# A change to a kernel

A Trainium2 kernel in raw Bass. Each change is traced through the code before it is run; then its result is given, and at the end why.

## The inputs

From the reference program:

~~~python
kernel_name = 'mk_cond_seq_d4_seqx_r4_98c09a'
~~~

The reference program's inputs, by name, type and shape:

~~~text
x: float32 [2, 1024, 256]
cond_1024: float32 [2, 256]
L0_cond_attention_weights: float32 [256, 16]
L0_cond_temperature: float32 [1, 1, 16]
L0_cond_values: float32 [256, 16, 64]
L0_cond_operator: float32 [1024, 256]
L0_cond_ff1: float32 [512, 256]
L0_cond_ff1_bias: float32 [1, 1, 256]
L0_cond_ff2: float32 [256, 256]
L0_cond_ff2_bias: float32 [1, 1, 256]
L0_cond_ln_gamma: float32 [256]
L0_cond_ln_beta: float32 [256]
L1_cond_norm1_w: float32 [256]
L1_cond_film1_w: float32 [256, 512]
L1_cond_film1_b: float32 [512]
L1_cond_q_w: float32 [256, 256]
L1_cond_q_b: float32 [256]
L1_cond_k_w: float32 [256, 256]
L1_cond_k_b: float32 [256]
L1_cond_v_w: float32 [256, 256]
L1_cond_v_b: float32 [256]
L1_cond_proj_w: float32 [256, 256]
L1_cond_proj_b: float32 [256]
L1_cond_norm2_w: float32 [256]
L1_cond_film2_w: float32 [256, 512]
L1_cond_film2_b: float32 [512]
L1_cond_mlp_w1: float32 [256, 1024]
L1_cond_mlp_b1: float32 [1024]
L1_cond_mlp_w2: float32 [1024, 256]
L1_cond_mlp_b2: float32 [256]
L2_cond_ln_g: float32 [256]
L2_cond_ln_b: float32 [256]
L2_cond_Wg: float32 [256, 256]
L2_cond_bg: float32 [256]
L2_cond_Wb: float32 [256, 256]
L2_cond_bb: float32 [256]
L2_cond_Wqkv: float32 [768, 256]
L2_cond_bqkv: float32 [768]
L2_cond_Wp: float32 [256, 256]
L2_cond_bp: float32 [256]
L2_cond_W1: float32 [1024, 256]
L2_cond_b1: float32 [1024]
L2_cond_W2: float32 [256, 1024]
L2_cond_b2: float32 [256]
L3_cond_W_ada: float32 [256, 256]
L3_cond_b_ada: float32 [256]
L3_cond_ln1_g: float32 [256]
L3_cond_ln1_b: float32 [256]
L3_cond_Wqkv: float32 [3072, 256]
L3_cond_qn_g: float32 [64]
L3_cond_qn_b: float32 [64]
L3_cond_kn_g: float32 [64]
L3_cond_kn_b: float32 [64]
L3_cond_Wout: float32 [256, 1024]
L3_cond_mlp_g: float32 [256]
L3_cond_mlp_b: float32 [256]
L3_cond_Wgate: float32 [8, 256]
L3_cond_fc1s: float32 [8, 1024, 256]
L3_cond_b1s: float32 [8, 1024]
L3_cond_fc2s: float32 [8, 256, 1024]
L3_cond_b2s: float32 [8, 256]
~~~

## The kernel

This version passes the check below. Parts that the changes do not touch are left out, as marked.

~~~python
from contextlib import ExitStack
import concourse.bass as bass
from concourse import mybir
F32 = mybir.dt.float32
BF16 = mybir.dt.bfloat16
F32R = mybir.dt.float32r
U32 = mybir.dt.uint32
ALU = mybir.AluOpType
ACT = mybir.ActivationFunctionType
AX = mybir.AxisListType
P = 128
B, S, D = 2, 1024, 256
T = B * S // P
TB = S // P
KF = D // P
C = 512
NC = B * S // C
TC = C // P
H = 16
# ... lines 20 to 232 left out
def layer0(nc, sems, g, x, w, w1, w2, w3, nt):
    EPS_ATT, EPS_LN = 1e-30, 1e-6
    FT = H * 64 // P
    with Stage(nc, sems, "l0") as s:
# ... lines 237 to 252 left out
        hmax, nmax, nbias = s.sb("half_max", [H, 2 * B]), s.sb("nmax", [H, B]), s.sb("nbias", [H, B])
# ... lines 254 to 258 left out
        oT = s.sb("oT", [P, KF, C])
# ... lines 260 to 267 left out
        bank = [s.ps(f"bank{i}") for i in range(8)]
# ... lines 269 to 310 left out
        def _(pool):
# ... lines 312 to 338 left out
            def finish(c):
                for t in range(c * TC, (c + 1) * TC):
                    pool.wait_ge(lnd, t + 1)
                    pool.tensor_tensor(X[:, t, :], X[:, t, :], gam[:, :], ALU.mult).then_inc(gained, 1)
                    pool.wait_ge(gained, t + 1)
                    pool.tensor_tensor(X[:, t, :], X[:, t, :], bet[:, :], ALU.add).then_inc(shifted, 1)
# ... lines 345 to 375 left out
        def _(act):
            for c in range(NC):
                act.wait_ge(xturned, (c + 1) * KF)
                act.activation(xT[:, 1, c * C:(c + 1) * C], bank[3 + c % 2 * 2][:, :], ACT.Copy).then_inc(xcopied_a, 1)
            act.wait_ge(vload, 16)
            for k in range(KF):
                act.activation(val[0][:, k, :], val32[:, k, :], ACT.Copy).then_inc(whi, 1)
            def csum_hi(c):
# ... lines 384 to 386 left out
                for k in range(KF):
                    act.activation(cp[0][:, k, :], csum[:, k, c * C:(c + 1) * C], ACT.Copy).then_inc(chi, 1)
            act.wait_ge(awl, 32)
            csum_hi(0)
            for b in range(B):
                act.wait_ge(attmax, b + 1)
                for c in range(S // C):
                    act.activation(att[:, b * S + c * C:b * S + (c + 1) * C], scores[b * 2 + c][0:H, :], ACT.Exp,
                                   bias=nbias[:, b:b + 1], scale=temp[:, 0:1]).then_inc(attexp, 1)
                if b == 0:
                    act.wait_ge(sel_m, 2)
                    act.activation(sel[:, :, :], self32, ACT.Copy).then_inc(selr, 1)
            def at_hi(n):
# ... lines 400 to 402 left out
                act.activation(ap[0][:, n % 3, :], aT[:, n % 2, :], ACT.Copy).then_inc(ahi, 1)
            act.wait_ge(rload, 16)
            for h in range(2):
                act.activation(op[0][:, h * FT // 2:(h + 1) * FT // 2, :], op32[:, h * FT // 2:(h + 1) * FT // 2, :],
                               ACT.Copy).then_inc(whi, 1)
            act.wait_ge(wload, NW)
            act.activation(ff1o[0][:, :, :], ff1[:, KF:2 * KF, :], ACT.Copy).then_inc(whi, 1)
            for c in range(NC):
                for j in range(FT):
# ... lines 412 to 415 left out
                    act.activation(rb[:, n % 2, :], bank[n % 2][:, :], ACT.Copy).then_inc(rbc, 1)
# ... lines 417 to 430 left out
                for m in range(KF):
                    act.activation(oT[:, m, :], bank[4 + m][:, :], ACT.Identity, bias=vec[:, m, b:b + 1]).then_inc(opc, 1)
                    act.activation(oTp[0][:, m, :], bank[4 + m][:, :], ACT.Identity, bias=vec[:, m, b:b + 1]).then_inc(opc, 1)
                for m in range(KF):
                    act.wait_ge(f1s, c * KF + m + 1)
                    act.activation(r1[:, m, :], bank[6 + m][:, :], ACT.Relu, bias=b1[:, m:m + 1]).then_inc(f1c, 1)
# ... lines 437 to 439 left out
        def _(pe):
# ... lines 441 to 450 left out
            def score(c):
# ... lines 452 to 546 left out
        def _(dve):
# ... lines 548 to 564 left out
            def maxima(b):
# ... lines 566 to 569 left out
                dve.tensor_tensor(nbias[:, b:b + 1], nmax[:, b:b + 1], temp[:, :], ALU.mult).then_inc(attmax, 1)
# ... lines 571 to 581 left out
            def rows(c, i):
# ... lines 583 to 586 left out
                step(dve.reciprocal(den[:, c % 2, dc], den[:, c % 2, dc]))
# ... lines 588 to 610 left out
            def layernorm_stats(c):
# ... lines 612 to 618 left out
                dve.reciprocal(rstd[:, ts], rstd[:, ts]).then_inc(stats, 1)
# ... lines 620 to 624 left out
            for c in range(NC):
                for j in range(FT):
# ... lines 627 to 647 left out
                    if c == NC - 1 and j in (2, 5):
                        dve.wait_ge(shifted, (1 if j == 2 else 2) * TC)
                        nt.dve_stats(dve, 0 if j == 2 else 1)
                    if c == NC - 1 and j == 6:
                        nt.dve_norm(dve, 0)
# ... lines 653 to 655 left out
                for m in range(KF):
                    dve.tensor_tensor(oTp[1][:, m, :], oT[:, m, :], oTp[0][:, m, :].bitcast(F32), ALU.subtract).then_inc(ohi, 1)
# ... lines 658 to 667 left out
class NormTurn:
    def __init__(self, s, X, gain, shift, ident, banks, eps, mean=True, bufs=2, name="norm"):
# ... lines 670 to 675 left out
        self.chain, self.inverse, self.root = s.sem(f"{name}_chain"), s.sem(f"{name}_inverse"), s.sem(f"{name}_root")
# ... lines 677 to 684 left out
    def dve_stats(self, dve, c):
        ts = slice(c * TC, (c + 1) * TC)
        for t in range(c * TC, (c + 1) * TC):
            dve.bn_stats(self.st[:, t, :], self.X[:, t, :]).then_inc(self.chain, 1)
        for i, t in enumerate(range(c * TC, (c + 1) * TC)):
            dve.wait_ge(self.chain, self.steps + i + 1)
            dve.bn_aggr(self.mv[:, t, :], self.st[:, t, :]).then_inc(self.chain, 1)
        self.steps += 2 * TC
        dve.wait_ge(self.chain, self.steps)
        if self.mean:
            self.step(dve, dve.tensor_scalar(self.rstd[:, ts], self.mv[:, ts, 1], self.eps, None, ALU.add))
        else:
            self.step(dve, dve.tensor_tensor(self.sq[:, ts], self.mv[:, ts, 0], self.mv[:, ts, 0], ALU.mult))
            self.step(dve, dve.scalar_tensor_tensor(self.rstd[:, ts], self.mv[:, ts, 1], self.eps, self.sq[:, ts],
                                                    ALU.add, ALU.add))
        dve.reciprocal(self.rstd[:, ts], self.rstd[:, ts]).then_inc(self.inverse, 1)
    def act_root(self, act, c):
        act.wait_ge(self.inverse, c + 1)
        ts = slice(c * TC, (c + 1) * TC)
        act.activation(self.rstd[:, ts], self.rstd[:, ts], ACT.Sqrt).then_inc(self.root, 1)
    def dve_norm(self, dve, c):
        dve.wait_ge(self.root, c + 1)
        if c >= 2:
            dve.wait_ge(self.turned, (c - 1) * KF)
        for t in range(TC):
            tt = c * TC + t
            slot = self.slot(c, t)
            if self.mean:
                ins = dve.tensor_scalar(slot, self.X[:, tt, :], self.mv[:, tt, 0:1], self.rstd[:, tt:tt + 1],
                                        ALU.subtract, ALU.mult)
            else:
                ins = dve.tensor_scalar(slot, self.X[:, tt, :], self.rstd[:, tt:tt + 1], None, ALU.mult)
        ins.then_inc(self.normed, 1)
# ... lines 718 to 726 left out
    def act_scale(self, act, c):
        b = c * C // S
        for kf in range(KF):
            act.wait_ge(self.turned, c * KF + kf + 1)
            act.activation(self.out[:, c % self.bufs, kf, :], self.banks[kf][:, :], ACT.Identity,
                           bias=self.shift[:, kf, b:b + 1], scale=self.gain[:, kf, b:b + 1]).then_inc(self.ready, 1)
    def wait_ready(self, eng, c):
        eng.wait_ge(self.ready, (c + 1) * KF)
class CarriedNorm(NormTurn):
    FIRST, SMALL = slice(0, TC * D), 3840
    def __init__(self, sems, carry, X, eps, mean, name):
# ... lines 738 to 743 left out
        self.chain, self.inverse, self.root, self.normed, self.turned, self.ready = (sems.sem(f"{name}_{n}") for n in (
            "chain", "inverse", "root", "normed", "turned", "ready"))
# ... lines 746 to 757 left out
def layer1_qkv(nc, sems, g, w, norm):
    with Stage(nc, sems, "l1qkv") as s:
# ... lines 760 to 766 left out
        bank = [s.ps(f"bank{i}") for i in range(8)]
        nt = norm.attach(s, g["gain"][:, 0], g["shift"][:, 0], g["ident"], bank[0:2])
        chain0, inverse0, root0, gained0, done0 = (s.sem(f"l0_{n}") for n in ("chain", "inverse", "root", "gained", "done"))
# ... lines 770 to 781 left out
        def _(act):
# ... lines 783 to 785 left out
            nt.act_root(act, 2)
            act.wait_ge(loaded, 48)
            act.activation(bqs[:, :], bq[:, :], ACT.Copy, scale=SC).then_inc(scaled, 1)
            act.wait_ge(scaled, 1)
            def qk(c):
                for n, (bias, sc) in enumerate(((bqs, SC), (bk, 1.0))):
                    for m in range(KF):
# ... lines 793 to 795 left out
                        act.activation(full[:, n * KF + m, :], bank[2 + n * KF + m][:, :], ACT.Identity,
                                       bias=bias[:, m:m + 1], scale=sc).then_inc(qkc, 1)
            for c in range(NC):
# ... lines 799 to 802 left out
                if c == 1:
                    nt.act_root(act, 3)
# ... lines 805 to 830 left out
        def _(dve):
            last = T - TC
            nt.dve_norm(dve, 1)
# ... lines 834 to 841 left out
            dve.reciprocal(rstd[:, :], rstd[:, :]).then_inc(inverse0, 1)
            nt.dve_stats(dve, 2)
# ... lines 844 to 865 left out
            for c in range(NC):
                if c + 2 < NC:
                    nt.dve_norm(dve, c + 2)
                values(c)
                if c == 0:
                    dve.wait_ge(done0, TC)
                    nt.dve_stats(dve, 3)
# ... lines 873 to 884 left out
def layer1_attention(nc, sems, g, w, nt):
    with Stage(nc, sems, "l1att") as s:
        X, qp, kp, vp, ident = g["X"], g["qp"], g["kp"], g["vp"], g["ident"]
        wp, bp = s.sb("wp", [P, KF, D]), g["l1_bp"]
        prob = s.sb("prob", [P, 2, S])
        pT = [s.sb(f"pT_{n}", [P, 2, TB, C], F32R) for n in ("hi", "lo")]
        oT = g["l1_oT"]
        nmax, total, inv = (s.sb(n, [P, T]) for n in ("nmax", "total", "inv"))
        score = [s.ps(f"score{i}", (P, S)) for i in range(2)]
        ring = [s.ps(f"ring{i}") for i in range(2)]
        ob = [s.ps(f"out{i}") for i in range(KF)]
        (loaded, xbs, scores, maxes, exps, filled, his, emptied, outs, outc, inverse) = (s.sem(n) for n in (
            "loaded", "bias_added", "scores", "maxes", "exps", "ring_filled", "turned_hi", "ring_emptied", "out_sum",
            "out_copied", "inverse"))
        ahead = s.sem("mlp_weights")
        block = s.block()
        def place(part, t, half):
            return pT[part][:, t // TC % 2, half * TC:(half + 1) * TC, (t % TC) * P:(t % TC + 1) * P]
        @block.sync
        def _(sp):
            sp.dma_start(wp[:, :, :], w["pw"].rearrange("(k p) n -> p k n", p=P)).then_inc(loaded, 16)
            sp.dma_start(bp[:, :], rows(w["pb"])).then_inc(loaded, 16)
            sp.dma_start(g["l1_w1first"], w["w1"].rearrange("(k p) n -> p k n", p=P)[:, :, 0:C]).then_inc(ahead, 16)
            sp.wait_ge(ahead, 16)
        @block.gpsimd
        def _(pool):
            pool.wait_ge(loaded, 32)
            for t in range(T):
                pool.tensor_tensor(X[:, t, :], X[:, t, :], bp[:, :], ALU.add).then_inc(xbs, 1)
        @block.tensor
        def _(pe):
            use = [0]
            def turn(t):
                pe.wait_ge(exps, t + 1)
                for half in range(2):
                    if use[0] >= 2:
                        pe.wait_ge(emptied, use[0] - 1)
                    for i in range(TC):
                        mm = pe.transpose(ring[use[0] % 2][:, i * P:(i + 1) * P],
                                          prob[:, t % 2, (half * TC + i) * P:(half * TC + i + 1) * P], ident[:, :])
                    mm.then_inc(filled, 1)
# ... lines 926 to 932 stand in the diff
                    for k in range(TB):
                        for i, (x, y) in enumerate(PASSES):
                            mm = pe.matmul(ob[m][:, :], vp[x][:, b * TB + k, m * P:(m + 1) * P], pT[y][:, gr % 2, k, :],
                                           start=k == 0 and i == 0, stop=k == TB - 1 and i == 2)
                    mm.then_inc(outs, 1)
            def project(gr):
                pe.wait_ge(outc, (gr + 1) * KF)
                if gr == 0:
                    pe.wait_ge(loaded, 32)
                for half in range(2):
                    pe.wait_ge(emptied, use[0] - 1)
                    for i in range(2):
                        for m in range(KF):
                            tk = half * 2 + i
                            mm = pe.matmul(ring[use[0] % 2][:, i * D:(i + 1) * D], oT[:, m, tk * P:(tk + 1) * P],
# ... lines 948 to 954 stand in the diff
                        pe.wait_ge(exps, t - 1)
                    for c in range(S // C):
                        for kf in range(KF):
                            for i, (x, y) in enumerate(PASSES):
                                mm = pe.matmul(score[t % 2][:, c * C:(c + 1) * C], qp[x][:, kf, t * P:(t + 1) * P],
# ... lines 960 to 970 stand in the diff
            def empty(t):
                for half in range(2):
                    dve.wait_ge(his, 2 * t + half + 1)
                    dve.tensor_tensor(place(1, t, half), ring[use[0] % 2][:, :].rearrange("p (k q) -> p k q", k=TC),
                                      place(0, t, half).bitcast(F32), ALU.subtract).then_inc(emptied, 1)
                    use[0] += 1
            def residual(gr):
                if gr == 0:
                    dve.wait_ge(xbs, T)
                for half in range(2):
                    dve.wait_ge(filled, use[0] + 1)
                    for i in range(2):
                        t = gr * TC + half * 2 + i
                        ins = dve.scalar_tensor_tensor(X[:, t, :], ring[use[0] % 2][:, i * D:(i + 1) * D],
                                                       inv[:, t:t + 1], X[:, t, :], ALU.mult, ALU.add)
# ... lines 986 to 1037 stand in the diff
        X = g["X"]
        w1, w2 = s.sb("w1", [P, KF, 4 * D]), s.sb("w2", [P, F, D])
        b1, b2 = s.sb("b1", [P, F]), s.sb("b2", [P, D])
        xb = s.sb("xb", [P, T, D])
        y = s.sb("y", [P, 4, C])
        yp = [s.sb(f"y_{n}", [P, 2, F, C], F32R) for n in ("hi", "lo")]
        w1p = [s.sb(f"w1_{n}", [P, KF, 4 * D], F32R) for n in ("hi", "lo")]
        w2p = [s.sb(f"w2_{n}", [P, F, D], F32R) for n in ("hi", "lo")]
        xp = [s.sb(f"x_{n}", [P, 2, KF, C], F32R) for n in ("hi", "lo")]
        bank = [s.ps(f"bank{i}") for i in range(8)]
        nt = norm.attach(s, g["gain"][:, 1], g["shift"][:, 1], g["ident"], bank[0:2])
        xbs, ups, upc, yhs, yls, downs, downc, whs, wls, xhs, xls = (s.sem(n) for n in (
            "bias_added", "up_sum", "gelu", "gelu_hi", "gelu_lo", "down_sum", "down_added", "weights_hi", "weights_lo",
            "x_hi", "x_lo"))
        first_lo, kept = s.sem("first_weights_lo"), s.sem("l2_weights")
        wloaded, loaded = [s.sem(f"w{i + 1}_loaded") for i in range(2)], s.sem("biases_loaded")
        quarters = [tuple(x[:, :, :].rearrange("p a b -> p (a b)")[:, q * C:(q + 1) * C] for x in (src, *parts))
                    for src, parts in ((w1, w1p), (w2, w2p)) for q in (0, 2, 1, 3)]
        for q in range(2):
            quarters[q] = g["l1_w1first"][:, q, :], *quarters[q][1:]
        block = s.block()
        @block.sync
        def _(sp):
            sp.dma_start(w1[:, :, C:], w["w1"].rearrange("(k p) n -> p k n", p=P)[:, :, C:]).then_inc(wloaded[0], 16)
            sp.dma_start(w2[:, :, :], w["w2"].rearrange("(k p) n -> p k n", p=P)).then_inc(wloaded[1], 16)
            sp.dma_start(b1[:, :], columns(w["b1"]), allow_slow_non_contiguous=True).then_inc(loaded, 16)
            sp.dma_start(b2[:, :], rows(w["b2"])).then_inc(loaded, 16)
            sp.wait_ge(first_lo, 2)
            for to, src in ((g["w2qkvT"], w2nd["WqkvT"]), (g["w2pT"], w2nd["WpT"])):
# ... lines 1067 to 1090 left out
        def _(act):
            def high(quads):
                for q in quads:
                    src, hi, lo = quarters[q]
                    if q >= 2:
                        act.wait_ge(wloaded[q // 4], 16)
                    act.activation(hi, src, ACT.Copy).then_inc(whs, 1)
            high(range(2))
            nt.act_scale(act, 0)
            nt.act_root(act, 3)
            high(range(2, 4))
            act.wait_ge(loaded, 32)
            for c in range(NC):
# ... lines 1104 to 1106 left out
                for j in range(F):
# ... lines 1108 to 1110 left out
                    if n in (3, 4):
                        high((2 * n - 2, 2 * n - 1))
# ... lines 1113 to 1115 left out
                    act.activation(y[:, n % 4, :], bank[2 + n % 4][:, :], ACT.Gelu, bias=b1[:, j:j + 1]).then_inc(upc, 1)
            for c in range(3):
                nxt.act_root(act, c)
# ... lines 1119 to 1154 left out
        def _(dve):
# ... lines 1156 to 1165 left out
            def residual(c):
                for t in range(c * TC, (c + 1) * TC):
                    dve.wait_ge(xbs, t + 1)
                    dve.wait_ge(downs, t // 2 + 1)
                    dve.tensor_tensor(X[:, t, :], bank[6 + t % TC // 2][:, (t % 2) * D:(t % 2 + 1) * D], xb[:, t, :],
                                      ALU.add).then_inc(downc, 1)
            nt.dve_norm(dve, 1)
# ... lines 1173 to 1176 left out
            nt.dve_stats(dve, 3)
            split(0)
            for c in range(NC):
                for j in range(F):
                    n = c * F + j
                    if c >= 2 and j == 1:
                        dve.wait_ge(downc, (c - 1) * TC)
                        nxt.dve_stats(dve, c - 2)
# ... lines 1185 to 1190 left out
                    if j == 4 and c + 2 < NC:
                        nt.dve_norm(dve, c + 2)
                if c >= 1:
                    residual(c - 1)
            dve.wait_ge(downc, (NC - 1) * TC)
            nxt.dve_stats(dve, 2)
            dve.wait_ge(nt.turned, 3 * KF)
            nxt.dve_norm(dve, 0)
            residual(NC - 1)
# ... lines 1200 to 1205 left out
class Heads:
# ... lines 1207 to 1209 left out
    def __init__(self, s, parts, V, out, ident, hd, vscale, tiles, pending):
# ... lines 1211 to 1214 left out
        self.prob = s.sb("prob", [P, 4, S])
        self.pT = s.sb("pT", [P, 2, TB, S])
        self.osb = s.sb("osb", [P, 2, C])
        self.nmax, self.total, self.inv = (s.sb(n, [P, 4]) for n in ("nmax", "total", "inv"))
        self.score = [s.ps(f"score{i}", (P, S)) for i in range(2)]
        self.ring = [s.ps(f"ring{i}") for i in range(2)]
        self.ob = [s.ps(f"out{i}") for i in range(2)]
# ... lines 1222 to 1224 left out
        (self.scores, self.maxes, self.exps, self.invs, self.scaled, self.turned, self.emptied_d, self.emptied_a,
         self.outs, self.ocopied) = (s.sem(n) for n in (
             "scores", "maxes", "exps", "inverses", "scaled", "turned", "emptied_by_dve", "emptied_by_act",
# ... lines 1228 to 1233 left out
    def sp_program(self, sp):
# ... lines 1235 to 1239 left out
        def load_v(n):
            b, at = n // H, n % H * self.hd
            self.need(sp, self.outs, n - 1)
# ... lines 1243 to 1266 left out
    def pe_program(self, pe):
        def score(g):
# ... lines 1269 to 1272 left out
            self.need(pe, self.exps, g - 1)
            for i, (x, y) in enumerate(PASSES):
                for c in range(2):
                    r = slice(c * self.hd, (c + 1) * self.hd)
                    mm = pe.matmul(self.score[t % 2][:, c * C:(c + 1) * C], self.Q[u][r, x, t * P:(t + 1) * P],
                                   self.K[u][r, y, :], start=i == 0, stop=i == 2)
            mm.then_inc(self.scores, 1)
        def turn(g):
# ... lines 1281 to 1283 left out
            for kk in range(TB):
                for half in range(2):
                    r = slice(half * P // 2, (half + 1) * P // 2)
                    mm = pe.transpose(self.ring[half][:, kk * P // 2:(kk + 1) * P // 2],
                                      self.prob[r, g % 4, kk * P:(kk + 1) * P], self.ident[r, r])
                    if kk == TB - 1:
                        mm.then_inc(self.turned, 1)
        def mix(n, kk):
            if kk == 0:
                pe.wait_ge(self.emptied_d, TB * (n + 1))
                pe.wait_ge(self.emptied_a, TB * (n + 1))
                pe.wait_ge(self.vloaded[n % 2], 16 * (n // 2 + 1))
                self.need(pe, self.ocopied, n - 1)
            for c in range(2):
                mm = pe.matmul(self.ob[n % 2][c * self.hd:(c + 1) * self.hd, :], self.vs[:, n % 2, kk, :],
                               self.pT[:, n % 2, kk, c * C:(c + 1) * C], start=kk == 0, stop=kk == TB - 1)
            if kk == TB - 1:
                mm.then_inc(self.outs, 1)
        for g in range(TB * self.N + self.LAG + TB):
            if g < TB * self.N:
                score(g)
# ... lines 1305 to 1308 left out
            if n >= 0:
                mix(n, kk)
    def empty(self, eng, g, half):
        n, t = divmod(g, TB)
        eng.wait_ge(self.turned, 2 * g + half + 1)
        if t == 0:
            self.need(eng, self.outs, n - 1)
        at = t * P + half * P // 2
        dst = self.pT[:, n % 2, :, at:at + P // 2]
        src = self.ring[half][:, :].rearrange("p (k q) -> p k q", k=TB)
        if half == 0:
            eng.tensor_copy(dst, src).then_inc(self.emptied_d, 1)
        else:
            eng.activation(dst, src, ACT.Copy).then_inc(self.emptied_a, 1)
    def dve_program(self, dve):
        for g in range(TB * self.N + self.LAG):
            if g < TB * self.N:
                t = g % TB
                dve.wait_ge(self.scores, g + 1)
                self.need(dve, self.exps, g - 3)
                dve.tensor_reduce(self.nmax[:, t % 4:t % 4 + 1], self.score[t % 2][:, :], AX.X, ALU.max,
                                  negate=True).then_inc(self.maxes, 1)
            if 1 <= g <= TB * self.N:
                q = (g - 1) % 4
                dve.wait_ge(self.exps, g)
                self.need(dve, self.scaled, g - 4)
                dve.reciprocal(self.inv[:, q:q + 1], self.total[:, q:q + 1]).then_inc(self.invs, 1)
            if g >= self.LAG:
                self.empty(dve, g - self.LAG, 0)
    def act_program(self, act):
        def ocopy(n):
            act.wait_ge(self.outs, n + 1)
            self.need(act, self.stored[n % 2], 32 * (n // 2))
            act.activation(self.osb[:, n % 2, :], self.ob[n % 2][:, :], ACT.Copy).then_inc(self.ocopied, 1)
        for g in range(TB * self.N + self.LAG + 2 * TB):
            if self.LAG <= g < TB * self.N + self.LAG:
                self.empty(act, g - self.LAG, 1)
            if g < TB * self.N:
                q = g % 4
                act.wait_ge(self.maxes, g + 1)
                self.need(act, self.turned, 2 * (g - 3))
                self.need(act, self.invs, g - 3)
                act.activation(self.prob[:, q, :], self.score[g % 2][:, :], ACT.Exp, bias=self.nmax[:, q:q + 1],
                               accum_out=self.total[:, q:q + 1]).then_inc(self.exps, 1)
# ... lines 1353 to 1355 left out
    def pool_program(self, pool):
        for g in range(TB * self.N):
            q = g % 4
            pool.wait_ge(self.invs, g + 1)
            pool.tensor_scalar(self.prob[:, q, :], self.prob[:, q, :], self.inv[:, q:q + 1], self.vscale,
# ... lines 1361 to 1371 left out
class NarrowPairs:
# ... lines 1373 to 1379 left out
    def __init__(self, s, parts, V, out, ident, hd, vscale, tiles, pending):
# ... lines 1381 to 1391 left out
        self.score = [s.ps(f"score{i}") for i in range(3)]
        self.ob = s.ps("out")
        self.loaded = [s.sem(f"loaded{i}") for i in range(self.SLOTS)]
        self.stored = [s.sem(f"stored{i}") for i in range(2)]
        (self.constants, self.staged, self.rowsums, self.maxes, self.high, self.split, self.turned, self.shifted,
         self.scores, self.exps, self.mixed, self.ocopied) = (s.sem(n) for n in (
# ... lines 1398 to 1456 left out
    def pe_program(self, pe):
# ... lines 1458 to 1467 left out
        def again(t, h, c):
            u, r = (self.N - 1) % self.SLOTS, 64 * h
            pe.wait_ge(self.maxes, 2 * TB * self.N)
# ... lines 1471 to 1476 left out
        def score(m, k, h, c):
# ... lines 1478 to 1484 left out
        def mix(m, k, part):
            g = TB * m + k
            if part == 0:
                pe.wait_ge(self.exps, 4 * (g + 1))
            if k == 0 and part == 0:
                pe.wait_ge(self.staged, m + 1)
                self.need(pe, self.ocopied, m)
            at, w = (part * C // 2, C // 2) if 0 < k < TB - 1 else (0, C)
            for h in range(2):
                for c in range(2):
                    r = self.mw * (2 * h + c)
                    mm = pe.matmul(self.ob[r:r + self.mw, at:at + w], self.vs[:, m % self.SLOTS, h, k, :],
                                   self.pT[:, g % 4, h, c * C + at:c * C + at + w], start=k == 0, stop=k == TB - 1)
            if at + w == C:
                mm.then_inc(self.mixed, 1)
# ... lines 1500 to 1515 left out
    def dve_program(self, dve):
        for m in self.TURNS:
            for k in range(TB):
# ... lines 1519 to 1523 left out
                for h in range(2):
                    at = h * TB + tr
                    dve.wait_ge(self.rowsums, (TB * mr + tr) * 2 + h + 1)
                    dve.tensor_reduce(self.nm[:, mr % 2, at:at + 1], self.rowb[h][:, :], AX.X, ALU.max,
                                      negate=True).then_inc(self.maxes, 1)
                if tr == TB - 1:
                    dve.wait_ge(self.maxes, 2 * TB * (mr + 1))
# ... lines 1531 to 1533 left out
                    dve.tensor_copy(parts[:, :, 0, :], nm).then_inc(self.high, 1)
                    dve.wait_ge(self.high, mr + 1)
# ... lines 1536 to 1541 left out
    def act_program(self, act):
        def ocopy(m):
            act.wait_ge(self.mixed, TB * (m + 1))
            self.need(act, self.stored[m % 2], 16 * self.STORES * (m // 2))
            act.activation(self.osb[:, m % 2, :], self.ob[:, :], ACT.Copy).then_inc(self.ocopied, 1)
        for m in self.TURNS:
            for k in range(TB):
                g = TB * m + k
                for h in (1, 0):
# ... lines 1551 to 1554 left out
                    for c in range(2):
# ... lines 1556 to 1559 left out
                        act.activation(self.pT[:, g % 4, h, c * C:(c + 1) * C], self.score[v % 3][:, :],
                                       ACT.Exp).then_inc(self.exps, 1)
# ... lines 1562 to 1574 left out
def layer2_qkv(nc, sems, g, w, norm):
    HD = D // H
    with Stage(nc, sems, "l2qkv") as s:
# ... lines 1578 to 1583 left out
        bank = [s.ps(f"bank{i}") for i in range(8)]
        nt = norm.attach(s, g["gain2"], g["shift2"], g["ident"], bank[0:2])
# ... lines 1586 to 1614 left out
        def _(act):
            nt.act_scale(act, 0)
            def qk(c):
                for n in range(4):
# ... lines 1619 to 1622 left out
                    act.activation(full[:, c % 2, n, :], bank[2 + n][:, :], ACT.Identity,
                                   bias=bc[:, m, i:i + 1]).then_inc(fulls, 1)
# ... lines 1625 to 1700 left out
class HeadsToTokens:
    J = H * 64 // P
    PIECES, LOADS = J * D // C, 4
    def __init__(self, sems, g, out):
# ... lines 1705 to 1707 left out
        self.high, self.split = sems.sem("l3o_weights_hi"), sems.sem("l3o_weights_lo")
# ... lines 1709 to 1713 left out
    def pool_split(self, pool, i):
        at = slice(i * C, (i + 1) * C)
        pool.tensor_copy(self.parts[0][:, at], self.wT[:, at]).then_inc(self.high, 1)
        pool.wait_ge(self.high, i + 1)
        pool.tensor_tensor(self.parts[1][:, at], self.wT[:, at], self.parts[0][:, at].bitcast(F32), ALU.subtract).then_inc(self.split, 1)
def project_out(nc, sems, g, name, o):
    J, W = o.J, 32
    with Stage(nc, sems, name) as s:
# ... lines 1722 to 1725 left out
        bank = [s.ps(f"bank{i}") for i in range(4)]
        tb = [s.ps(f"turned{kf}") for kf in range(KF)]
        lgb = s.ps("logits")
        zeroed, padded, his, los, sums, added, turned, xcopied, lgs, kept, back = (s.sem(n) for n in (
# ... lines 1730 to 1744 left out
        def _(act):
            def copy(c):
                for kf in range(KF):
# ... lines 1748 to 1750 left out
                    act.activation(xT[:, c % 2, kf, :], tb[kf][:, :], ACT.Copy).then_inc(xcopied, 1)
            for c in range(NC):
# ... lines 1753 to 1755 left out
                for j in range(J):
                    act.activation(parts[0][:, c % 2, j, :], o.raw[:, c % 2, j, :], ACT.Copy).then_inc(his, 1)
# ... lines 1758 to 1761 left out
        def _(pe):
            def turn(c):
                pe.wait_ge(added, (c + 1) * TC)
# ... lines 1765 to 1776 left out
            for c in range(NC):
                for t in range(TC):
                    n = c * 2 + t // 2
                    if n >= 4 and t % 2 == 0:
                        pe.wait_ge(added, (n - 3) * 2)
# ... lines 1782 to 1802 left out
        def _(dve):
# ... lines 1804 to 1812 left out
            for c in range(NC):
                for t in range(c * TC, (c + 1) * TC):
                    dve.wait_ge(sums, t // 2 + 1)
                    dve.tensor_tensor(X[:, t, :], bank[t // 2 % 4][:, (t % 2) * D:(t % 2 + 1) * D], X[:, t, :],
                                      ALU.add).then_inc(added, 1)
# ... lines 1818 to 1824 left out
class ResultsL2:
# ... lines 1826 to 1828 left out
        (self.out, self.total), self.g, self.w = out, g, w
# ... lines 1830 to 1832 left out
        self.oT = [[early[:, i * C:(i + 1) * C] for i in range(4)],
                   [late[:, i * C:(i + 1) * C] for i in range(3)] + [g["l2_oT"][:, :]]]
        self.inv = V[:, H:2 * H, :, :].rearrange("p n t d -> p (n t d)").rearrange("p (c j w) -> p c j w", c=NC // B, j=self.J)
# ... lines 1836 to 1851 left out
    def sp_results(self, sp, b):
        sp.dma_start(self.g["l2_sums"][:, b, :], self.flat(self.total, b)).then_inc(self.sl[b], 16)
# ... lines 1854 to 1857 left out
    def dve_inverse(self, dve, b):
        sm = self.g["l2_sums"][:, b, :]
        dve.wait_ge(self.sl[b], 16)
        dve.reciprocal(sm, sm).then_inc(self.inverted[b], 1)
# ... lines 1862 to 1873 left out
    def dve_divide(self, dve, c):
        dve.wait_ge(self.loaded[c], 16 * self.J)
        dve.wait_ge(self.inv_loaded[c], 16 * self.J)
        for j in range(self.J):
            o = self.piece(c, j)
            dve.tensor_tensor(o, o, self.inv[:, c % (NC // B), j, :], ALU.mult).then_inc(self.divided, 1)
# ... lines 1880 to 1902 left out
def layer3_qkv(nc, sems, g, w, o):
# ... lines 1904 to 1906 left out
    with Stage(nc, sems, "l3qkv") as s:
# ... lines 1908 to 1910 left out
        nt = NormTurnParts(s, X, g["gain3"], g["shift3"], ident, [tb[:, kf * C:(kf + 1) * C] for kf in range(KF)], 1e-5)
# ... lines 1912 to 1921 left out
        (sums, copied, squared, vs, vc, ch, inverse, root, normed, turned, fulls, his, los) = (s.sem(n) for n in (
            "qk_sum", "qk_copied", "squared", "v_sum", "v_copied", "chain", "inverse", "root", "normed", "turned",
            "full", "hi", "lo"))
        outs, added, ln2, inverse2, root2, scaled2, shifted2, done2, epsd = (s.sem(f"l2_{n}") for n in (
# ... lines 1926 to 1948 left out
        def _(pe):
# ... lines 1950 to 1961 left out
            def out(c, bank):
                pe.wait_ge(o.divided, (c + 1) * J)
                for t in range(TC):
# ... lines 1965 to 1967 left out
                    if t % 2 == 1:
                        mm.then_inc(outs, 1)
# ... lines 1970 to 1972 left out
            pe.wait_ge(added, TC)
            for tt in range(T):
# ... lines 1975 to 1977 left out
                for j in range(6):
                    i, half = divmod(j, 2)
                    if tt == 0 and j == 2:
                        pe.wait_ge(added, 2 * TC)
# ... lines 1982 to 1999 left out
                    if tt >= 1 and j == 3:
# ... lines 2001 to 2003 left out
                        if tt in OUT:
                            pe.wait_ge(added, (OUT[tt] + 1) * TC)
# ... lines 2006 to 2010 left out
        def _(act):
# ... lines 2012 to 2019 left out
            def round_hi(tt, i):
# ... lines 2021 to 2023 left out
                act.activation(hi[:, i, :], full[:, i, :], ACT.Copy).then_inc(his, 1)
            for tt in range(T):
# ... lines 2026 to 2031 left out
                for i in range(2):
                    act.wait_ge(sums, tt * 2 + i + 1)
                    act.activation(qk[:, tt % 2, i * W:(i + 1) * W], sumb[i][:, :], ACT.Copy).then_inc(copied, 1)
                    if tt >= 1 and i == 0:
                        act.wait_ge(inverse, tt)
# ... lines 2037 to 2044 left out
                act.activation(vsb[tt % 2], sumb[2][:, :], ACT.Copy).then_inc(vc, 1)
                act.wait_ge(inverse, tt + 1)
                if tt == 0:
                    act.wait_ge(epsd, 1)
                act.activation(rstd[:, tt % 2, :], ss[:, tt % 2, :], ACT.Sqrt, bias=heps[:, 0:1], scale=1.0 / HD).then_inc(root, 1)
# ... lines 2050 to 2061 left out
        def _(dve):
# ... lines 2063 to 2074 left out
            def residual(c, bank):
                for t in range(TC):
                    tt = c * TC + t
                    dve.wait_ge(outs, tt // 2 + 1)
                    dve.tensor_tensor(X[:, tt, :], bank[:, t * D:(t + 1) * D], X[:, tt, :], ALU.add).then_inc(added, 1)
            steps = [0]
            def stats(c):
                cs = slice(c * TC, (c + 1) * TC)
                for t in range(c * TC, (c + 1) * TC):
                    dve.wait_ge(added, t + 1)
# ... lines 2085 to 2092 left out
                dve.reciprocal(rstd2[:, cs], rstd2[:, cs]).then_inc(inverse2, 1)
# ... lines 2094 to 2100 left out
            def finish(c):
                dve.wait_ge(root2, c + 1)
                for t in range(TC):
                    tt = c * TC + t
                    dve.wait_ge(scaled2, tt + 1)
                    dve.wait_ge(shifted2, tt + 1)
                    dve.scalar_tensor_tensor(X[:, tt, :], nt.xn[:, c % 2 * TC + t, :], rstd2[:, tt:tt + 1], X[:, tt, :],
                                             ALU.mult, ALU.add).then_inc(done2, 1)
# ... lines 2109 to 2124 left out
            for tt in range(T):
# ... lines 2126 to 2129 left out
                dve.tensor_reduce(ss[:, u, :], sq[:, :].rearrange("p (n d) -> p n d", d=HD), AX.X, ALU.add).then_inc(inverse, 1)
# ... lines 2131 to 2174 left out
class ExpertWeights:
    F = 4 * D // P
    QW = 4
    def __init__(self, nc, sems, sb, w):
# ... lines 2179 to 2184 left out
        self.high = [sems.sem(f"moe_w{m + 1}_hi") for m in range(2)]
# ... lines 2186 to 2192 left out
    def round_high(self, act, e, m, q):
        if q == 0:
            act.wait_ge(self.loaded[m][e % 2], 16 * (e // 2 + 1))
        act.activation(self.place(0, e, m, q), self.raw(e, m, q), ACT.Copy).then_inc(self.high[m], 1)
    def low(self, eng, e, m, q):
        eng.wait_ge(self.high[m], e * self.QW + q + 1)
# ... lines 2199 to 2206 left out
def layer3_experts(nc, sems, g, w, out, ew):
# ... lines 2208 to 2213 left out
    with Stage(nc, sems, "choose") as s:
        X, ident = g["X"], g["ident"]
        bank = [s.ps(f"bank{i}") for i in range(6)]
# ... lines 2217 to 2423 left out
        def _(act):
            act.wait_ge(exped, 1)
            act.activation(lg[:, :, :], lg[:, :, :], ACT.Exp).then_inc(exped, 1)
# ... lines 2427 to 2430 left out
            act.wait_ge(inverse, 1)
# ... lines 2432 to 2436 left out
            def tokens(e):
# ... lines 2438 to 2441 left out
                for kf in range(KF):
                    for to, sem in ((gT[:, e % 2, kf, :], gts), (gp[0][:, e % 2, kf, :], ghs)):
                        act.activation(to, tb[:, kf * CAP:(kf + 1) * CAP], ACT.Identity,
                                       bias=g["mlpb"][:, kf:kf + 1], scale=g["mlpg"][:, kf:kf + 1]).then_inc(sem, 1)
            tokens(0)
            act.wait_ge(bl, 16 * 2 * E)
            for e in range(E):
                for q in range(PAIRS):
                    act.wait_ge(ups, e * PAIRS + q + 1)
                    for j in (2 * q, 2 * q + 1):
# ... lines 2452 to 2454 left out
                        act.activation(y[:, j, :], up_sum, ACT.Gelu_apprx_tanh, bias=b1[:, e, j:j + 1]).then_inc(gelus, 1)
                        if j % 2:
                            if e >= 2 and q == 0:
                                act.wait_ge(downs, e - 1)
                            act.activation(yp[0][:, e % 2, j, :], up_sum, ACT.Gelu_apprx_tanh,
                                           bias=b1[:, e, j:j + 1]).then_inc(yodd, 1)
# ... lines 2461 to 2468 left out
        def _(dve):
# ... lines 2470 to 2490 left out
            def norm(k):
# ... lines 2492 to 2500 left out
                elif k == T + T // 2 + 1:
                    dve.wait_ge(ln, 2 * T + 1)
                    dve.reciprocal(rstd[:, :], rstd[:, :]).then_inc(inverse, 1)
# ... lines 2504 to 2506 left out
            for k in range(STEPS):
                step(dve.scalar_tensor_tensor(cand[:, :], digit[:, :], 2 * (STEPS - 1 - k), cur[:, 0:1].broadcast_to([P, 4]),
                                              ALU.logical_shift_left, ALU.bitwise_or))
                for j in range(1, 4):
                    ins = dve.tensor_scalar(hit[:, j - 1, :], G[:, :], cand[:, j:j + 1].bitcast(F32), 0.0, ALU.is_ge, ALU.add,
                                            accum_out=cnts[:, j:j + 1])
# ... lines 2513 to 2519 left out
            dve.tensor_scalar(gt[:, :], G[:, :], kth, 0.0, ALU.is_gt, ALU.add, accum_out=cnt[:, 0:1]).then_inc(counts, 1)
            dve.tensor_scalar(eq[:, :], G[:, :], kth, 0.0, ALU.is_equal, ALU.add, accum_out=cnt[:, 1:2]).then_inc(counts, 1)
# ... lines 2522 to 2539 left out
            def mark(e):
                at = posT[:, e * T:(e + 1) * T].unsqueeze(2).broadcast_to([P, T, VALS])
                for half, op in ((0, ALU.is_lt), (1, ALU.is_ge)):
                    dve.scalar_tensor_tensor(valh[:, e, :, half, :], at, float(P), val[:, e, :, :], op, ALU.mult).then_inc(halved, 1)
# ... lines 2544 to 2712 left out
~~~

## The check

Each version is built for the chip and then run in the instruction-level simulator with its race detector on. The run must end, and the outputs must be finite and agree with the reference within bounds. A version can fail by a data race, a semaphore race, a deadlock, NaN or inf, wrong values, a read of memory that it has not written, or a refusal by the build. The simulator fills memory that was never written with NaN and refuses most reads of bytes that still belong to an earlier tile.

## Change 1, to the kernel above

~~~diff
--- before.py
+++ after.py
@@ -926,7 +926,7 @@
                     use[0] += 1
             def mix(gr):
                 b = gr * TC // TB
-                pe.wait_ge(emptied, use[0])
+                pe.wait_ge(emptied, 2 * TC * (gr + 1) + 2 * gr)
                 if gr >= 1:
                     pe.wait_ge(outc, gr * KF)
                 for m in range(KF):
@@ -948,7 +948,7 @@
                                            wp[:, m, :], start=m == 0, stop=m == KF - 1)
                     mm.then_inc(filled, 1)
                     use[0] += 1
-            for t in range(T + 1):
+            for t in range(T + 2):
                 if t < T:
                     b = t // TB
                     if t >= 2:
@@ -960,11 +960,11 @@
                                                kp[y][:, kf, b * S + c * C:b * S + (c + 1) * C],
                                                start=kf == 0 and i == 0, stop=kf == KF - 1 and i == 2)
                     mm.then_inc(scores, 1)
-                if t >= 1:
+                if t > 1 and t % TC == 1:
+                    mix(t // TC - 1)
+                    project(t // TC - 1)
+                if 1 <= t <= T:
                     turn(t - 1)
-                    if t % TC == 0:
-                        mix(t // TC - 1)
-                        project(t // TC - 1)
         @block.vector
         def _(dve):
             use, added = [0], {}
@@ -986,52 +986,54 @@
                     ins.then_inc(emptied, 1)
                     use[0] += 1
                 added[gr] = use[0]
-            for t in range(T + 1):
+            def finish(gr):
+                dve.wait_ge(exps, (gr + 1) * TC)
+                dve.reciprocal(inv[:, gr * TC:(gr + 1) * TC], total[:, gr * TC:(gr + 1) * TC]).then_inc(inverse, 1)
+                dve.wait_ge(inverse, gr + 1)
+                if gr == NC - 1:
+                    nt.dve_norm(dve, 0)
+                residual(gr)
+            for t in range(T + 2):
                 if t < T:
                     dve.wait_ge(scores, t + 1)
                     dve.tensor_reduce(nmax[:, t:t + 1], score[t % 2][:, :], AX.X, ALU.max, negate=True).then_inc(maxes, 1)
-                if t >= 1:
+                if t > 1 and t % TC == 1:
+                    finish(t // TC - 1)
+                if 1 <= t <= T:
                     empty(t - 1)
-                    if T - 4 < t < T:
-                        dve.wait_ge(emptied, added[t - T + 3])
-                        nt.dve_stats(dve, t - T + 3)
-                    if t == T:
-                        nt.dve_norm(dve, 0)
-                    if t % TC == 0:
-                        gr = t // TC - 1
-                        dve.wait_ge(exps, t)
-                        dve.reciprocal(inv[:, gr * TC:(gr + 1) * TC], total[:, gr * TC:(gr + 1) * TC]).then_inc(inverse, 1)
-                        dve.wait_ge(inverse, gr + 1)
-                        residual(gr)
+                if T - 2 <= t <= T:
+                    c = t - T + 2
+                    dve.wait_ge(emptied, added[c])
+                    nt.dve_stats(dve, c)
         @block.scalar
         def _(act):
             def high(t):
                 for half in range(2):
-                    use = 2 * (t + t // TC) + half
+                    use = 2 * (t + max(t - 1, 0) // TC) + half
                     act.wait_ge(filled, use + 1)
                     if t % TC == 0 and half == 0 and t >= 2 * TC:
                         act.wait_ge(outs, (t // TC - 1) * KF)
                     act.activation(place(0, t, half), ring[use % 2][:, :].rearrange("p (k q) -> p k q", k=TC),
                                    ACT.Copy).then_inc(his, 1)
-            for t in range(T + 1):
-                if t >= 1:
+            for t in range(T + 2):
+                if t > 1 and t % TC == 1:
+                    gr = t // TC - 1
+                    if gr >= 1:
+                        act.wait_ge(filled, gr * (2 * TC + 2))
+                    for m in range(KF):
+                        act.wait_ge(outs, gr * KF + m + 1)
+                        act.activation(oT[:, m, :], ob[m][:, :], ACT.Copy).then_inc(outc, 1)
+                if 1 <= t <= T:
                     high(t - 1)
+                if t == T:
+                    for c in range(3):
+                        nt.act_root(act, c)
                 if t < T:
                     act.wait_ge(maxes, t + 1)
                     if t >= 2:
-                        act.wait_ge(filled, 2 * (t - 1) + 2 * ((t - 1) // TC))
+                        act.wait_ge(filled, 2 * (t - 1) + 2 * (max(t - 2, 0) // TC))
                     act.activation(prob[:, t % 2, :], score[t % 2][:, :], ACT.Exp, bias=nmax[:, t:t + 1],
                                    accum_out=total[:, t:t + 1]).then_inc(exps, 1)
-                if t == T:
-                    for c in range(3):
-                        nt.act_root(act, c)
-                if t >= 1 and t % TC == 0:
-                    gr = t // TC - 1
-                    if gr >= 1:
-                        act.wait_ge(filled, (gr + 1) * TC * 2 + gr * 2)
-                    for m in range(KF):
-                        act.wait_ge(outs, gr * KF + m + 1)
-                        act.activation(oT[:, m, :], ob[m][:, :], ACT.Copy).then_inc(outc, 1)
 def layer1_mlp(nc, sems, g, w, w2nd, norm, nxt):
     F = 4 * D // P
     with Stage(nc, sems, "l1mlp") as s:
~~~

### Trace

1. The hunks in order.
   - PE `mix`: the wait on `emptied` becomes `2 * TC * (gr + 1) + 2 * gr`.
   - PE loop: `range(T + 2)`. `mix`/`project` move to `t % TC == 1`, before `turn(t - 1)`. This touches `ring`, `ob`, `filled`, `outs`.
   - DVE loop: a new `finish(gr)` (`exps`, `inverse`, `inv`, `X`) runs before `empty(t - 1)`. `dve_stats` runs at t = 14..16, and `dve_norm(0)` runs inside `finish(3)`.
   - ACT `high`: `use` changes from `2 * (t + t // TC) + half` to `2 * (t + max(t - 1, 0) // TC) + half`.
   - ACT loop: the oT copies come before `high(t - 1)`, `act_root` moves ahead of the exp position, and the exp's `filled` wait changes, as does the wait before the oT copies.

2. Constants: T = 16, TB = 8, TC = 4, NC = 4, KF = 2. The diff allocates no tile, so space does not change.

3. Ring fill order on PE.
   - t = 1..4 run `turn(0..3)`, uses 0..7.
   - t = 5 runs `score(5)`, `mix(0)`, `project(0)` (uses 8, 9), then `turn(4)` (uses 10, 11).
   - `turn(5..7)` takes uses 12..17, t = 9 puts `project(1)` on 18, 19, and `turn(8)` takes 20, 21.
   - t = 17 runs `mix(3)`, `project(3)` on 38, 39.
   - The old loop ran `turn(3)`, `mix(0)`, `project(0)` at t = 4 and then `turn(4)` at t = 5. The sequence of ring fills is therefore unchanged; only the scores move relative to it.

4. Is the `mix` constant right? For gr = 0, 1, 2, 3 it gives 8, 18, 28, 38. `use[0]` at those points is 8, 18, 28, 38. These agree.

5. Do the oT copies overwrite oT too early? `filled >= gr * (2 * TC + 2)` is 10, 20, 30 for gr = 1, 2, 3. `project(0)` ends at count 10, `project(1)` at 20 and `project(2)` at 30, so each copy follows the project that reads the old oT. Closed.

6. Does the exp overwrite `prob[:, t % 2]` before `turn(t - 2)` has read it? `turn(3)` ends at count 8, and at t = 5 the wait is 2·4 + 2·(3 // 4) = 8. `turn(4)` ends at count 12, and at t = 6 the wait is 10 + 2·(4 // 4) = 12. At t = 10, `turn(8)` ends at 22 and the wait is 18 + 2·(8 // 4) = 22. This one holds.

7. Which fill does `high(t)` wait for?
   - t = 0: use 0. t = 3: 2·(3 + 2 // 4) = 6. t = 5: 2·(5 + 4 // 4) = 12. All three match step 3.
   - t = 4: 2·(4 + 3 // 4) = 8, while `turn(4)` fills uses 10 and 11.
   - t = 8: 2·(8 + 7 // 4) = 18, while `turn(8)` fills 20 and 21. t = 12: 2·(12 + 11 // 4) = 28 against 30.
   
   The first tile of every group after group 0 is two uses low. Those uses belong to `project`.

8. Does another wait hide the shortfall at `high(4)`? On ACT at t = 5, the code waits `outs` 1 and 2, copies oT, and then `high(4)` half 0 does `act.wait_ge(filled, 9)` and reads `ring[0]`. Count 9 is `project(0)` half 0. The wait for `outs` applies only from `t >= 2 * TC`. Nothing ahead of this read asks for count 11, so the bank holds projected rows rather than transposed probabilities.

9. Is the read ordered against PE's refill of `ring[0]`? `turn(4)` waits `exps >= 5` and `emptied >= 9`. Exp 4 was issued on ACT at t = 4, before `high(4)`. `emptied` 9 comes from DVE's `residual(0)` half 0, which waits only on `filled` 9, `xbs`, and `inverse` behind `exps` 4. Neither depends on the ACT read. PE may write `ring[0]` while ACT reads it, so the pair is unordered. The Trainium skill's PSUM page states that two engines on one bank and quadrant at once is a collision, reads against reads included. DVE's residual and ACT's `high(4)` are also both released by `filled` 9 and both read `ring[0]`.

10. The consequence on DVE: `empty(4)` has no `filled` wait of its own, only `dve.wait_ge(his, 2 * t + half + 1)`, which is 9. `high(4)` raises `his` to 9 on the wrong fill. DVE then reads `ring[0]` for the low part while `turn(4)` half 0 may be writing uses 10's data there. `turn(4)` does not wait for that empty; its `emptied` 9 is already met by the residual. A second unordered pair follows, and it holds on every schedule because no semaphore path joins them.

11. Could the run stop before that? `project(0)` waits `outc` 2, given by the copies before `high(4)`; `emptied` 7 and 8 come from `empty(3)` at t = 4. `finish(0)` waits `exps` 4 and `filled` 9, 10, all available. `score(5)` waits `exps` 4. No cycle appears up to the faulty read, and an early threshold cannot add a block.

12. The moved statistics: `added[0..2]` are set by `finish` at t = 5, 9, 13, before t = 14..16. At t = 16 ACT runs `high(15)` and then the roots, and DVE runs `empty(15)` and then stats 2. `finish(3)` at t = 17 finds `root` reachable. No fault there.

13. Weighing: the counts in `mix`, the exp wait and the oT wait hold. `high` at t = 4, 8, 12 waits for the projection's fill and leaves ACT and DVE reads of a ring bank unordered with PE's transposes. Wrong values would follow as well, but the race detector should meet the unordered accesses first, around tile 4. The forecast is a data race on the ring bank.

Verdict before the run: it fails with a data race (chance of passing: 2 in 100).

### Result

The version failed with a data race.

~~~text
PsumBankConflict: PSUM bank conflict (core 0): Activation READ(l1att_ring0) and the earlier DVE READ(l1att_ring0) both use PSUM bank 4, partitions 0-31, and nothing orders them: the earlier instruction is DVE instruction #359 and engine Activation is only synchronized with DVE instructions through #355.
Prior Instruction I-3180 : DVE TensorScalarPtr out=[dt.float32@X_set+256:[[4096, 128], [1, 256]]] in=[dt.float32@l1att_ring0_set+256:[[512, 128], [1, 256]], dt.float32@l1att_inv_set+1:[[16, 128], [1, 1]], dt.float32@X_set+256:[[4096, 128], [1, 256]]] op0=AluOpType.mult reverse0=False op1=AluOpType.add reverse1=False apply_transpose=False is_tensor_scalar_addr=False is_scalar_tensor_tensor=True is_tensor_tensor_scan=False negate_second_output=False  update:S[l1att_ring_emptied]++1
Current Instruction I-3377 : ACT Activation wait:S[l1att_ring_filled]>=9 out=[dt.float32r@l1att_pT_hi_set+4096:[[8192, 128], [512, 4], [1, 128]]] in=[dt.float32@l1att_ring0_set:[[512, 128], [1, 512]], 0, 1, 0] func=ActivationFunctionType.Copy  update:S[l1att_turned_hi]++1
~~~

## Trying a fix

Step 9 names this pair: the message's `filled` >= 9 on ACT is `high(4)` half 0, and DVE #359 is `residual(0)` reading `l1att_ring0`+256. Step 7 locates the fault, the new `use` line. The repair must give `high(4)` use 10, and likewise for tiles 8 and 12.

~~~diff
--- before.py
+++ after.py
@@ -1010,5 +1010,5 @@
             def high(t):
                 for half in range(2):
-                    use = 2 * (t + max(t - 1, 0) // TC) + half
+                    use = 2 * (t + t // TC) + half
                     act.wait_ge(filled, use + 1)
                     if t % TC == 0 and half == 0 and t >= 2 * TC:
~~~

The fill order did not change, so `2 * (t + t // TC) + half` gives 10, 20 and 30 for tiles 4, 8 and 12. `high(4)` then waits for `filled` 11, which PE raises only after `emptied` 9, behind the residual's read. A deadlock is the new risk, but `turn(4)` needs only `exps` 5 and `emptied` 9 and 10, none of them behind `high(4)`. The left-out norm code is a small remaining risk. Chance of passing: 94 in 100.

The patched version passed the check.

The pass confirms that use 10 for `high(4)`, and likewise 20 and 30 for tiles 8 and 12, closes the race without bringing a deadlock; the patched version was not run on a chip. The patch cures the fault and gives up nothing of the moved `mix`, `project`, `finish` and oT copies. The other thresholds that the change rewrote, among them those of `mix`, the exp and the oT copies, passed together, and no run tested one alone.

## Why change 1 failed

The deciding rule is on the Trainium skill's PSUM page: two engines on one bank and quadrant collide, reads against reads included. Before the change `2 * (t + t // TC) + half` protected these lines, because it made ACT wait for the fill of its own tile. A chip would be harmed whenever the reads overlap, and `high(4)` is released on the wrong fill in any case, so it copies projected rows unless `turn(4)` happens to refill the bank first (not run).

The trace in hindsight. The forecast was right. Steps 7 and 8 decided it: use 8 against the real 10 for tile 4, with nothing earlier on ACT asking for count 11. Step 9 then named the reported pair, although it led with PE's refill of the same bank; the message reports the DVE and ACT reads. The PE pairs of steps 9 and 10 were not reported by the run. The patched version does not have them, since `high(4)` waits for 11. Its pass settles in the simulator the moved statistics of step 12 and the absence of a cycle in step 11, because it keeps that order.

To carry over. When a consumer's slot index is rewritten as a closed formula after a loop is reordered, list the producer's real use numbers at each group boundary and compare; here the fill order had not changed, so the old formula still held.
